# A change to a kernel

A Trainium2 kernel in raw Bass. Each change is traced through the code before it is run; then its result is given, and at the end why.

## The inputs

From the reference program:

~~~python
kernel_name = 'mk_decoder_postln_d1_seqx_r4_e0d5b6'
~~~

The reference program's inputs, by name, type and shape:

~~~text
x: float32 [2, 1024, 256]
ctx_1024: float32 [2, 77, 256]
mask_BxSxS2_ik1: int32 [2, 1024, 77]
L0_attn_Wq: float32 [256, 256]
L0_attn_Wk: float32 [256, 256]
L0_attn_Wv: float32 [256, 256]
L0_xattn_Wq: float32 [256, 256]
L0_xattn_bq: float32 [256]
L0_xattn_Wk: float32 [256, 256]
L0_xattn_bk: float32 [256]
L0_xattn_Wv: float32 [256, 256]
L0_xattn_bv: float32 [256]
L0_xattn_Wo: float32 [256, 256]
L0_xattn_bo: float32 [256]
L0_ffn_Wg: float32 [256, 8]
L0_ffn_bg: float32 [8]
L0_ffn_W1: float32 [8, 256, 512]
L0_ffn_b1: float32 [8, 512]
L0_ffn_W2: float32 [8, 512, 256]
L0_ffn_b2: float32 [8, 256]
L0_ffn_gamma: float32 [256]
L0_ffn_beta: float32 [256]
~~~

## The kernel

This version passes the check below. Parts that the changes do not touch are left out, as marked.

~~~python
from contextlib import ExitStack
import concourse.bass as bass
from concourse import mybir
ALU = mybir.AluOpType
ACT = mybir.ActivationFunctionType
AX_X = mybir.AxisListType.X
F32 = mybir.dt.float32
BF16 = mybir.dt.bfloat16
I32 = mybir.dt.int32
U32 = mybir.dt.uint32
P = 128
B, S, D = 2, 1024, 256
H, HD = 16, 16
SC = 77
NE, F = 8, 512
NT = B * S // P
C2 = D // P
TG = B * S // 512
GH = 4
NG = H // GH
NGRP = B * NG
KT = S // P
UNITS = 2 * NGRP
STEPS = KT * GH
VW = 32
PR = 8
EPS = 1e-5
INV4 = 0.25
MASKED = -4.0e9
MAXROW = 96
KROWS = 98
AHEAD = 5
Q_BLOCKS = ((0, 0, 3), (48, 0, 2), (80, 0, 1))
K_BLOCKS = ((0, 0, 1), (16, 0, 1), (32, 0, 1), (48, 1, 1), (64, 1, 1), (80, 2, 1))
EC = 17
MASK_STEPS = 9
GATE_STEPS = 12
LATE = 17
LOADS = len(Q_BLOCKS) + len(K_BLOCKS)
FC = F // P
def build(nc, t):
    with ExitStack() as ctx:
        def sb(name, shape, dt=F32):
            return ctx.enter_context(nc.sbuf_tensor(name, shape, dt))
        def sem(name):
            return ctx.enter_context(nc.semaphore(name))
        bank = [ctx.enter_context(nc.psum_tensor(f"bank{i}", [P, 512], F32)) for i in range(4, 8)]
        quad = ctx.enter_context(nc.psum_tensor("quad", [P, 4, 512], F32))
        bank = [quad[:, i, :] for i in range(4)] + [b[:, :] for b in bank]
        scratch = {w: nc.dram_tensor(f"{w}_parts", (NGRP, 3, HD, GH * S), BF16, kind="Internal").ap()
# ... lines 51 to 55 left out
        w_in = {n: sb(n, [P, C2, D]) for n in ("wq", "wk", "wv", "cwq", "cwk", "cwv", "cwo")}
# ... lines 57 to 62 left out
        k2T = sb("k2T", [P, 2, B * SC])
# ... lines 64 to 69 left out
        cbq, cbk = sb("cbq", [P, 2]), sb("cbk", [P, 2])
# ... lines 71 to 77 left out
        first = ctx.enter_context(ExitStack())
        def sb1(name, shape, dt=F32):
            return first.enter_context(nc.sbuf_tensor(name, shape, dt))
        xT = sb1("xT", [P, C2, B * S])
        parts = sb1("parts", [P, 3, 3, 512], BF16)
        rest = sb1("rest", [P, 2, 512])
# ... lines 84 to 125 left out
        qk_ready, hi_done, rest_done, mid_done, parts_done = map(sem, ("qk_ready", "hi_done", "rest_done", "mid_done", "parts_done"))
        parts_stored = [sem(f"parts_stored{i}") for i in range(3)]
        v_ready, v_done, v_zeroed = sem("v_ready"), sem("v_done"), sem("v_zeroed")
        ones_set = sem("ones_set")
        stack_loaded = [sem(f"stack_loaded{i}") for i in range(2)]
        vslot_loaded = [sem(f"vslot_loaded{i}") for i in range(2)]
        max_ready, max_taken = sem("max_ready"), sem("max_taken")
        neg_hi, neg_parts, neg_turned, neg_rows = map(sem, ("neg_hi", "neg_parts", "neg_turned", "neg_rows"))
        neg_loaded = sem("neg_loaded")
# ... lines 135 to 138 left out
        cross_ready, k2_done, v2_done = sem("cross_ready"), sem("k2_done"), sem("v2_done")
# ... lines 140 to 144 left out
        o2_ready, o2_recip, o2_done, o2_turned, o2T_done = map(sem, ("o2_ready", "o2_recip", "o2_done", "o2_turned", "o2T_done"))
        y2_ready, y2_done = sem("y2_ready"), sem("y2_done")
        x2_done, x2_turned, x2T_done, x2h_done, x2l_done = map(sem, ("x2_done", "x2_turned", "x2T_done", "x2h_done", "x2l_done"))
        logits_ready, gate_step, gap_done, gap_exp = map(sem, ("logits_ready", "gate_step", "gap_done", "gap_exp"))
        gates_done, gates_turned, gT_done, bias_ready, acc_set = map(sem, ("gates_done", "gates_turned", "gT_done", "bias_ready", "acc_set"))
        w_fetched = [sem("w1_fetched"), sem("w2_fetched")]
        out_done = sem("out_done")
        w_split = sem("w_split")
        h_ready, hid_done, hh_done, hl_done = map(sem, ("h_ready", "hid_done", "hh_done", "hl_done"))
        e_ready, e_added = sem("e_ready"), sem("e_added")
        block = ctx.enter_context(nc.Block())
        QK_JOBS, V_JOBS = 4 * TG, 2 * TG
        def unit_slot(k):
            return (k // 2) % 2
        @block.sync
        def _(sp):
            sp.dma_start(w_in["wq"][:, :, :], t["wqT"].rearrange("(c p) n -> p c n", p=P)).then_inc(loaded["w_loaded"], 16)
            for g in range(TG):
                sp.dma_start(xT[:, :, g * 512:(g + 1) * 512],
                             t["xT"].rearrange("(c p) n -> p c n", p=P)[:, :, g * 512:(g + 1) * 512]).then_inc(xT_loaded[g], 16)
                if g == 0:
                    for n in ("wk", "wv"):
                        sp.dma_start(w_in[n][:, :, :], t[n + "T"].rearrange("(c p) n -> p c n", p=P)).then_inc(loaded["w_loaded"], 16)
                    sp.dma_start(ident[:, :], t["ident"]).then_inc(loaded["const_loaded"], 16)
            late = [(w_in[n][:, :, :], t[n].rearrange("(c p) n -> p c n", p=P)) for n in ("cwq", "cwk", "cwv", "cwo")]
            late += [(ctxT[:, :, :], t["ctxT"].rearrange("(c p) n -> p c n", p=P)),
# ... lines 171 to 177 left out
            with nc.allow_non_contiguous_dma(reason="small bias vectors go over the partitions"):
                for dst, src in late:
                    sp.dma_start(dst, src).then_inc(loaded["x_loaded"], 16)
            sp.dma_start(maski[:, :, :], t["mask"].rearrange("(n p) s -> p n s", p=P)).then_inc(mask_loaded, 16)
            sp.dma_start(xres[:, :, :], t["x"].rearrange("(n p) d -> p n d", p=P)).then_inc(loaded["x_loaded"], 16)
            def store_parts(n):
                g, job = n // 4, n % 4
                w, half, b = "qk"[job // 2], job % 2, g // 2
                sp.wait_ge(parts_done, n + 1)
                for part in range(3):
                    for gg in range(2):
                        layout = {"q": "d (h j s) -> h j d s", "k": "d (j h s) -> h j d s"}[w]
                        dst = scratch[w][b * NG + half * 2 + gg, part, :, :].rearrange(layout, h=2, s=512)[g % 2]
                        sp.dma_start(dst,
                                     parts[gg * 64:gg * 64 + 64, n % 3, part, :]).then_inc(parts_stored[n % 3], 16)
            def load_group(gi, slot):
                for row, part, n in Q_BLOCKS:
                    src = scratch["q"][bass.ds(gi, 1), part:part + n, :, :].rearrange("o r d s -> (o r d) s")
                    sp.dma_start(qstack[slot][row:row + n * HD, :, :, :].rearrange("p h j s -> p (h j s)"), src).then_inc(stack_loaded[slot], 16)
                for row, part, n in K_BLOCKS:
                    src = scratch["k"][bass.ds(gi, 1), part:part + n, :, :].rearrange("o r d s -> (o r d) s")
                    sp.dma_start(kstack[slot][row:row + n * HD, :, :].rearrange("p j s -> p (j s)"), src).then_inc(stack_loaded[slot], 16)
                sp.dma_start(vslot[slot][:, :, :, :].rearrange("p k j c -> p (k j c)"),
                             v_all[:, bass.ds(gi, 1), :, :, :].rearrange("p o k j c -> p (o k j c)")).then_inc(vslot_loaded[slot], 16)
            def load_negmax(rows_done, k1):
                slot, half = unit_slot(k1), k1 % 2
                sp.wait_ge(neg_rows, rows_done)
                for part in range(2):
                    sp.dma_start(qstack[slot][MAXROW + part:MAXROW + part + 1, half, :, :],
                                 negrows[part * 16:part * 16 + 16, k1 % 2, :]).then_inc(neg_loaded, 16)
            for n in range(QK_JOBS):
                store_parts(n)
            for s in range(3):
                sp.wait_ge(parts_stored[s], 96 * len(range(s, QK_JOBS, 3)))
            sp.wait_ge(v_done, V_JOBS)
            load_group(0, 0)
            load_group(1, 1)
            load_negmax(1, 0)
            def sp_unit(it, k, last):
                u = it * 4 + k
                if not (last and k == 3):
                    load_negmax(u + 2, k + 1)
                if k % 2 == 1 and not last:
                    sp.wait_ge(probs_used, u * STEPS + (STEPS + PR))
                    load_group(it * 2 + (k // 2 + 2), unit_slot(k))
            with sp.Fori(0, 3) as it:
                for k in range(4):
                    sp_unit(it, k, False)
            for k in range(4):
                sp_unit(3, k, True)
            def fetch_expert(e):
                sp.dma_start(w1raw[:, :, :], t["w1"][bass.ds(e, 1), :, :].rearrange("o (c p) f -> p (o c) f", p=P)).then_inc(w_fetched[0], 16)
                sp.dma_start(w2raw[:, :, :], t["w2"][bass.ds(e, 1), :, :].rearrange("o (c p) f -> p (o c) f", p=P)).then_inc(w_fetched[1], 16)
            sp.wait_ge(o_normed, UNITS + 1)
            fetch_expert(0)
            with sp.Fori(1, NE) as e:
                sp.wait_ge(w_split, e * 5)
                fetch_expert(e)
            out_v = t["out"].rearrange("(n p) d -> p n d", p=P)
            for n in range(NT):
                sp.wait_ge(out_done, n + 1)
                sp.dma_start(out_v[:, n, :], acc[:, n, :]).then_inc(out_stored, 16)
            sp.wait_ge(out_stored, 16 * NT)
        @block.tensor
        def _(pe):
            def project(g):
                pe.wait_ge(xT_loaded[g], 16)
                for job in range(4):
                    n = 4 * g + job
                    if n == 0:
                        pe.wait_ge(loaded["w_loaded"], 48)
                    if n >= 4:
                        pe.wait_ge(rest_done, n - 3)
                    w = w_in[("wq", "wk")[job // 2]]
                    half = job % 2
                    for c in range(C2):
                        mm = pe.matmul(bank[n % 4], w[:, c, half * P:half * P + P], xT[:, c, g * 512:g * 512 + 512],
                                       start=(c == 0), stop=(c == C2 - 1))
                    mm.then_inc(qk_ready, 1)
                for pair in range(2):
                    m = 2 * g + pair
                    if m >= 2:
                        pe.wait_ge(v_done, m - 1)
                    for i in range(2):
                        tok = g * 512 + (2 * pair + i) * P
                        for c in range(C2):
                            mm = pe.matmul(bank[4 + m % 2][:, i * D:(i + 1) * D], xT[:, c, tok:tok + P], w_in["wv"][:, c, :],
                                           start=(c == 0), stop=(c == C2 - 1))
                    mm.then_inc(v_ready, 1)
            for g in range(TG):
                project(g)
            def max_pair(u, k, p):
                slot, half, j, qt = unit_slot(k), k % 2, p // 4, p % 4
                pe.wait_ge(max_taken, u * 16 + p + 1)
                q = qstack[slot][0:MAXROW, half, j, qt * P:qt * P + P]
                for e in range(2):
                    mm = pe.matmul(bank[2 * (p % 2) + e], q, kstack[slot][0:MAXROW, j, e * 512:e * 512 + 512],
                                   start=True, stop=True)
                mm.then_inc(max_ready, 1)
            def turn_negmax(u, k, first=False):
                if not first:
                    pe.wait_ge(o_normed, u)
                pe.wait_ge(neg_parts, u + 1)
                pe.transpose(bank[7].bitcast(BF16)[0:32, 0:P], negparts[:, k % 2, :], ident16[:, :]).then_inc(neg_turned, 1)
            def scores(u, k, i):
                slot, half, kt, j = unit_slot(k), k % 2, i // 4, i % 4
                pe.wait_ge(probs_ready, u * STEPS + i + 1)
                mm = pe.matmul(bank[4 + i % 2], kstack[slot][0:KROWS, j, kt * P:kt * P + P],
                               qstack[slot][0:KROWS, half, j, :], start=True, stop=True)
                mm.then_inc(scores_ready, 1)
                return mm
            def values(u, k, i):
                slot, kt, j = unit_slot(k), i // 4, i % 4
                pe.wait_ge(probs_ready, u * STEPS + i + 3)
                pe.matmul(bank[6][32 * j:32 * j + VW, :], vslot[slot][:, kt, j, :], probs[:, i % PR, :],
                          start=(kt == 0), stop=(kt == KT - 1), skip_group_check=True).then_inc(probs_used, 1)
            pe.wait_ge(loaded["x_loaded"], 16 * (LATE + 1))
            for half in range(2):
                for c in range(C2):
                    mm = pe.matmul(bank[6][:, half * B * SC:(half + 1) * B * SC], w_in["cwk"][:, c, half * P:half * P + P], ctxT[:, c, :],
                                   start=(c == 0), stop=(c == C2 - 1))
            mm.then_inc(cross_ready, 1)
            for b in range(B):
                for c in range(C2):
                    mm = pe.matmul(bank[7][0:SC, b * D:(b + 1) * D], ctxT[:, c, b * SC:(b + 1) * SC], w_in["cwv"][:, c, :],
                                   start=(c == 0), stop=(c == C2 - 1))
            mm.then_inc(cross_ready, 1)
            pe.wait_ge(k2_done, 1)
            pe.wait_ge(v2_done, 1)
            pe.wait_ge(parts_done, QK_JOBS)
            pe.wait_ge(v_done, V_JOBS)
            pe.wait_ge(ones_set, 3)
            pe.wait_ge(stack_loaded[0], 16 * LOADS)
            for p in range(16):
                max_pair(0, 0, p)
            turn_negmax(0, 0, first=True)
            for p in range(AHEAD):
                max_pair(1, 1, p)
            pe.wait_ge(neg_loaded, 32)
            scores(0, 0, 0)
            scores(0, 0, 1)
            when = {2 * (p - AHEAD): (1, p) for p in range(AHEAD, 16)}
            when.update({22: (2, 0), 25: (2, 1), 27: (2, 2), 29: (2, 3)})
            def unit(it, k, last):
                u = it * 4 + k
                gi2 = it * 2 + k // 2
                for i in range(STEPS):
                    if i == 0:
                        if k % 2 == 0:
                            pe.wait_ge(vslot_loaded[unit_slot(k)], 16 * (it + 1))
                        pe.wait_ge(o_copied, u + 1)
                    values(u, k, i)
                    if i + 2 < STEPS:
                        mm = scores(u, k, i + 2)
                    elif not (last and k == 3):
                        if i + 2 == STEPS:
                            pe.wait_ge(neg_loaded, u * 32 + 64)
                        scores(u + 1, k + 1, i + 2 - STEPS)
                    if i in when:
                        ahead, p = when[i]
                        if not (last and k + ahead > 3):
                            if (ahead, p) == (2, 0) and (k + 2) % 2 == 0:
                                n_load = it + 1 + (1 if k + 2 > 3 else 0)
                                pe.wait_ge(stack_loaded[unit_slot(k + 2)], n_load * 16 * LOADS)
                            max_pair(u + ahead, k + ahead, p)
                    if i == 23 and not (last and k == 3):
                        turn_negmax(u + 1, k + 1)
                if not (last and k + 2 > 3):
                    max_pair(u + 2, k + 2, AHEAD - 1)
                pe.wait_ge(o_copied, u + 2)
                if not (last and k == 3):
                    pe.wait_ge(neg_rows, u + 2)
                else:
                    pe.wait_ge(o_normed, u + 1)
                for qt in range(4):
                    tr = pe.transpose(bank[7][:, qt * P:qt * P + P], outT[:, qt * P:qt * P + P], ident[:, :])
                tr.then_inc(o_turned, 1)
            with pe.Fori(0, 3) as it:
                for k in range(4):
                    unit(it, k, False)
            for k in range(4):
                unit(3, k, True)
            def cross_group(b, tt):
# ... lines 361 to 371 left out
                for half in range(2):
                    for c in range(C2):
                        mm = pe.matmul(bank[6 + half], w_in["cwq"][:, c, half * P:half * P + P], x1T[:, c, :], start=(c == 0), stop=(c == C2 - 1))
                    mm.then_inc(q2_ready, 1)
                pe.wait_ge(q2_done, g * 2 + 2)
                def scores2(i):
                    n = g * 4 + i
                    pe.wait_ge(s2_taken, n + 1)
                    for e in range(4):
                        mm = pe.matmul(bank[e][:, 0:4 * SC], q2T[:, e // 2, i * P:i * P + P],
                                       kbd[:, bass.ds(b, 1), e // 2, 4 * (e % 2):4 * (e % 2) + 4, :].rearrange("p o h s -> p (o h s)"),
                                       start=True, stop=True)
                    mm.then_inc(s2_ready, 1)
                def values2(i):
                    n = g * 4 + i
# ... lines 387 to 398 left out
                    for h in range(H):
                        mm = pe.matmul(bank[6][:, h * (HD + 1):(h + 1) * (HD + 1)], pT[:, i % 2, h, :],
                                       v2[:, bass.ds(b, 1), h, :].rearrange("p o c -> p (o c)"), start=True, stop=True)
                    mm.then_inc(o2_ready, 1)
                def project2(i):
                    n = g * 4 + i
                    pe.wait_ge(o2_done, n + 2)
                    pe.wait_ge(y2_done, n + 1)
                    for c in range(C2):
                        tr = pe.transpose(bank[7][:, c * P:c * P + P], o2[:, i % 2, c * P:c * P + P], ident[:, :])
                    tr.then_inc(o2_turned, 1)
                    pe.wait_ge(o2T_done, n + 1)
                    for c in range(C2):
                        mm = pe.matmul(bank[7][:, D:2 * D], o2T[:, c, :], w_in["cwo"][:, c, :], start=(c == 0), stop=(c == C2 - 1))
                    mm.then_inc(y2_ready, 1)
                scores2(0)
                for i in range(4):
# ... lines 416 to 426 left out
            with pe.Fori(0, TG) as g:
# ... lines 428 to 433 left out
                for i in range(4):
                    for c in range(C2):
                        mm = pe.matmul(bank[6][:, i * NE:(i + 1) * NE], x2T[:, c, i * P:i * P + P], wg[:, c, :], start=(c == 0), stop=(c == C2 - 1))
                mm.then_inc(logits_ready, 1)
                pe.wait_ge(gates_done, g + 1)
                for i in range(4):
# ... lines 440 to 442 left out
                for i in range(4):
                    mm = pe.matmul(bank[i // 2][:, (i % 2) * D:(i % 2 + 1) * D], gT[:, i, :], b2[:, :], start=True, stop=True)
                mm.then_inc(bias_ready, 1)
                pe.wait_ge(acc_set, g * 4 + 4)
                pe.wait_ge(x2l_done, g * 2 + 2)
            def hidden(e, eo, g):
                n = (e * 2 + eo) * TG + g
                if g == 0:
                    pe.wait_ge(w_split, (e * 2 + eo) * 5 + 5)
                (wh, wl), tok = w1[eo], slice(g * 512, g * 512 + 512)
                for fc in range(FC):
                    pe.wait_ge(hid_done, n * FC + fc + 1)
                    terms = [(w, x, c) for c in range(C2) for w, x in ((wh, x2h), (wh, x2l), (wl, x2h))]
                    for k, (w, x, c) in enumerate(terms):
                        mm = pe.matmul(bank[fc], w[:, c, fc * P:fc * P + P], x[:, c, tok], start=(k == 0), stop=(k == len(terms) - 1))
                    mm.then_inc(h_ready, 1)
            def output(e, eo, g):
                n = (e * 2 + eo) * TG + g
                wh, wl = w2[eo]
                pe.wait_ge(hl_done, n * FC + 2 * FC)
                for i in range(4):
                    pe.wait_ge(e_added, n * 4 + i + 1)
                    terms = [(a, w, fc) for fc in range(FC) for a, w in ((hh, wh), (hl, wh), (hh, wl))]
                    for k, (a, w, fc) in enumerate(terms):
                        mm = pe.matmul(bank[4 + i][:, 0:D], a[:, g % 2, fc, i * P:i * P + P], w[:, fc, :], start=(k == 0), stop=(k == len(terms) - 1))
                    mm.then_inc(e_ready, 1)
            def expert_pair(e, last):
                for k in range(2 * TG):
                    if k < 2 * TG - 1:
                        hidden(e, (k + 1) // TG, (k + 1) % TG)
                    elif not last:
                        hidden(e + 1, 0, 0)
                    output(e, k // TG, k % TG)
            hidden(0, 0, 0)
            with pe.Fori(0, NE // 2 - 1) as e:
                expert_pair(e, False)
            expert_pair(NE // 2 - 1, True)
        @block.vector
        def _(dve):
            def split(n):
                hi, mid, low = (parts[:, n % 3, i, :] for i in range(3))
                dve.wait_ge(hi_done, n + 1)
                dve.tensor_tensor(rest[:, n % 2, :], bank[n % 4], hi, ALU.subtract).then_inc(rest_done, 1)
                dve.wait_ge(rest_done, n + 1)
                dve.tensor_copy(mid, rest[:, n % 2, :]).then_inc(mid_done, 1)
                dve.wait_ge(mid_done, n + 1)
                dve.tensor_tensor(low, rest[:, n % 2, :], mid, ALU.subtract).then_inc(parts_done, 1)
            for n in range(QK_JOBS):
                split(n)
            dve.wait_ge(cross_ready, 2)
            dve.tensor_tensor(v2[:, :, :, 0:HD].rearrange("p b h d -> p b h d"),
                              bank[7][0:SC, :].rearrange("p (b h d) -> p b h d", b=B, d=HD),
                              rows["cbv"][0:SC, :].rearrange("p (o h d) -> p o h d", o=1, d=HD).to_broadcast([SC, B, H, HD]),
                              ALU.add).then_inc(v2_done, 1)
            def reduce_max(u, k, p):
                dve.wait_ge(max_ready, u * 16 + p + 1)
                dve.tensor_reduce(rowmax[:, k % 2, p:p + 1], quad[:, 2 * (p % 2):2 * (p % 2) + 2, :].rearrange("p a n -> p (a n)"),
                                  AX_X, ALU.max).then_inc(max_taken, 1)
            def negate(u, k):
                m, hi, low = rowmax[:, k % 2, :], negparts[:, k % 2, 0:16], negparts[:, k % 2, 16:32]
                dve.wait_ge(max_taken, u * 16 + 18)
                dve.tensor_scalar(hi, m, -1.0, None, ALU.mult).then_inc(neg_hi, 1)
                dve.wait_ge(neg_hi, u + 1)
                dve.scalar_tensor_tensor(low, m, -1.0, hi, ALU.mult, ALU.subtract).then_inc(neg_parts, 1)
                dve.wait_ge(neg_turned, u + 1)
                dve.tensor_copy(negrows[:, k % 2, :], bank[7].bitcast(BF16)[0:32, 0:P]).then_inc(neg_rows, 1)
            for p in range(16):
                reduce_max(0, 0, p)
            negate(0, 0)
            for p in range(AHEAD):
                reduce_max(1, 1, p)
            def unit(it, k, last):
                u = it * 4 + k
                if not (last and k == 3):
                    for p in range(AHEAD, 16):
                        reduce_max(u + 1, k + 1, p)
                    negate(u + 1, k + 1)
                if not (last and k + 2 > 3):
                    for p in range(AHEAD):
                        reduce_max(u + 2, k + 2, p)
                sums = bank[7].rearrange("p (q j c) -> p q j c", q=4, c=VW)
                dve.wait_ge(o_turned, u + 2)
                dve.reciprocal(rden[:, :].rearrange("p (q j) -> p q j", q=4), sums[:, :, :, HD]).then_inc(o_recip, 1)
                dve.wait_ge(o_recip, u + 1)
                inv = rden[:, :].rearrange("p (q j o) -> p q j o", q=4, o=1).to_broadcast([P, 4, GH, HD])
                dst = attn[:, bass.ds(it, 1), k, :, :].rearrange("p o q (j d) -> p (o q) j d", d=HD)
                dve.tensor_tensor(dst, sums[:, :, :, 0:HD], inv, ALU.mult).then_inc(o_normed, 1)
            with dve.Fori(0, 3) as it:
                for k in range(4):
# ... lines 532 to 535 left out
            def link(ins):
                ins.then_inc(chain, 1)
                links[0] += 1
                dve.wait_ge(chain, links[0])
# ... lines 540 to 568 left out
            def norm_tile(out, n, src=xres):
                return dve.tensor_scalar(out, src[:, bass.ds(n, 1), :].rearrange("p o d -> p (o d)"),
                                         lnv[:, MEAN, bass.ds(n, 1)], lnv[:, RSTD, bass.ds(n, 1)], ALU.subtract, ALU.mult)
            def cross_group(b, tt):
# ... lines 573 to 576 left out
                def take(i):
                    n = g * 4 + i
                    dve.wait_ge(s2_ready, n + 1)
                    dve.wait_ge(p2_turned, n * 4 + 4)
                    dve.tensor_tensor(sc2[:, i % 2, :, :].rearrange("p (e h) s -> p e h s", e=4),
                                      quad[:, :, 0:4 * SC].rearrange("p e (h s) -> p e h s", s=SC),
                                      keep[:, bass.ds(n, 1), :].rearrange("p o (u s) -> p o u s", u=1).to_broadcast([P, 4, 4, SC]),
                                      ALU.mult).then_inc(s2_taken, 1)
                def rowmax2(i):
                    n = g * 4 + i
                    dve.wait_ge(s2_filled, n + 1)
                    dve.tensor_reduce(max2[:, i % 2, :], sc2[:, i % 2, :, :], AX_X, ALU.max).then_inc(s2_max, 1)
                def copy_turned(i):
                    n = g * 4 + i
                    dve.wait_ge(o2_ready, n + 1)
                    for q in (1, 3):
                        dve.wait_ge(p2_turned, n * 4 + q + 1 + 8)
                        dve.tensor_copy(pT[:, i % 2, 4 * q:4 * q + 4, :].rearrange("p h q -> p (h q)"), bank[5][0:SC, :]).then_inc(pT_dve, 1)
                def normalise2(i):
                    n = g * 4 + i
                    dve.wait_ge(o2_ready, n + 3)
                    o = bank[6][:, 0:H * (HD + 1)].rearrange("p (h c) -> p h c", c=HD + 1)
                    dve.reciprocal(rden2[:, :], o[:, :, HD]).then_inc(o2_recip, 1)
                    dve.wait_ge(o2_recip, n + 1)
                    dve.tensor_tensor(o2[:, i % 2, :].rearrange("p (h d) -> p h d", d=HD), o[:, :, 0:HD],
                                      rden2[:, :].rearrange("p (h o) -> p h o", o=1).to_broadcast([P, H, HD]), ALU.mult).then_inc(o2_done, 1)
                def residual2(i):
                    n = g * 4 + i
                    dve.wait_ge(y2_ready, n + 1)
                    dve.wait_ge(x1b_done, g + 2)
                    dve.tensor_tensor(xres[:, bass.ds(n, 1), :].rearrange("p o d -> p (o d)"), bank[7][:, D:2 * D], x1b[:, i, :],
                                      ALU.add).then_inc(y2_done, 1)
# ... lines 609 to 628 left out
            with dve.Fori(0, TG) as g:
# ... lines 630 to 632 left out
                for c in range(C2):
                    dve.wait_ge(x2h_done, g * 2 + c + 1)
                    dve.tensor_tensor(x2l[:, c, bass.ds(g * 512, 512)], bank[4 + c], x2h[:, c, bass.ds(g * 512, 512)],
                                      ALU.subtract).then_inc(x2l_done, 1)
                steps = [0]
                def step(ins):
                    ins.then_inc(gate_step, 1)
                    steps[0] += 1
                    dve.wait_ge(gate_step, g * GATE_STEPS + steps[0])
# ... lines 642 to 648 left out
                step(mx)
                dve.tensor_tensor(gw[:, :, 0], top[:, :, 1], top[:, :, 0], ALU.subtract).then_inc(gap_done, 1)
                for i in range(4):
                    mx = dve.max_index(topi[:, i, :], top[:, i, :], logits[:, i, :])
# ... lines 653 to 672 left out
                assert steps[0] == GATE_STEPS
            dve.wait_ge(gates_done, TG)
            dve.wait_ge(acc_set, NT)
            def split_hidden(e, eo, g):
                n = (e * 2 + eo) * TG + g
                for fc in range(FC):
                    m = n * FC + fc
                    dve.wait_ge(hid_done, m + FC + 1)
                    if fc == 0:
                        dve.wait_ge(e_ready, n * 4 + (EC - 4))
                    dve.tensor_copy(hh[:, g % 2, fc, :], hid[:, fc, :]).then_inc(hh_done, 1)
                    dve.wait_ge(hh_done, m + 1)
                    dve.tensor_tensor(hl[:, g % 2, fc, :], hid[:, fc, :], hh[:, g % 2, fc, :], ALU.subtract).then_inc(hl_done, 1)
            def add_expert(e, eo, g):
                n = (e * 2 + eo) * TG + g
                for i in range(4):
                    dve.wait_ge(e_ready, n * 4 + (i + 1 + EC))
                    if i == 0:
                        dve.wait_ge(e_added, n * 4 + 4)
                    dve.scalar_tensor_tensor(acc[:, g * 4 + i, :], bank[4 + i][:, 0:D],
                                             gates[:, g * 4 + i, bass.ds(e * 2 + eo, 1)], acc[:, g * 4 + i, :],
                                             ALU.mult, ALU.add).then_inc(e_added, 1)
            def expert_pair(e, last):
                for k in range(2 * TG):
                    if k < 2 * TG - 1:
                        split_hidden(e, (k + 1) // TG, (k + 1) % TG)
                    elif not last:
                        split_hidden(e + 1, 0, 0)
                    add_expert(e, k // TG, k % TG)
# ... lines 702 to 704 left out
            expert_pair(NE // 2 - 1, True)
            dve.wait_ge(e_added, 4 * NE * TG + 4)
            for n in range(NT):
                bn = dve.bn_stats(stats[:, n, :], acc[:, n, :])
# ... lines 709 to 714 left out
                link(dve.tensor_tensor(acc[:, n, :], acc[:, n, :], xres[:, n, :], ALU.add))
                link(dve.bn_stats(stats[:, n, :], acc[:, n, :]))
            moments()
            for n in range(NT):
                dve.tensor_scalar(acc[:, n, :], acc[:, n, :], lnv[:, MEAN, n:n + 1], lnv[:, RSTD, n:n + 1],
                                  ALU.subtract, ALU.mult).then_inc(out_done, 1)
        @block.scalar
        def _(act):
            def high(n):
                act.wait_ge(qk_ready, n + 1)
                if n >= 3:
                    act.wait_ge(parts_stored[n % 3], 96 * (n // 3))
                act.activation(parts[:, n % 3, 0, :], bank[n % 4], ACT.Copy).then_inc(hi_done, 1)
            def keep_values(m):
                act.wait_ge(v_ready, m + 1)
                g, pair = m // 2, m % 2
                for i in range(2):
                    tile = 4 * g + 2 * pair + i
                    b, kt = tile // KT, tile % KT
                    cp = act.activation(v_all[:, b * NG:(b + 1) * NG, kt, :, 0:HD],
                                        bank[4 + m % 2][:, i * D:(i + 1) * D].rearrange("p (g j d) -> p g j d", g=NG, d=HD), ACT.Copy)
                cp.then_inc(v_done, 1)
            act.wait_ge(v_zeroed, 2)
            for g in range(TG):
                for job in range(4):
                    high(4 * g + job)
                keep_values(2 * g)
                keep_values(2 * g + 1)
            act.wait_ge(cross_ready, 1)
            for half in range(2):
                cp = act.activation(k2T[:, half, :], bank[6][:, half * B * SC:(half + 1) * B * SC], ACT.Identity, bias=cbk[:, half:half + 1])
            cp.then_inc(k2_done, 1)
            def exps(u, k, i):
                n = u * STEPS + i
                act.wait_ge(scores_ready, n + 1)
                act.wait_ge(probs_used, n + 1)
                act.activation(probs[:, i % PR, :], bank[4 + i % 2], ACT.Exp, scale=INV4).then_inc(probs_ready, 1)
            def unit(it, k):
                u = it * 4 + k
                for i in range(STEPS):
                    exps(u, k, i)
                act.wait_ge(probs_used, u * STEPS + STEPS + PR)
                act.wait_ge(o_turned, u + 1)
                act.activation(outT[:, :], bank[6], ACT.Copy).then_inc(o_copied, 1)
            with act.Fori(0, 4) as it:
                for k in range(4):
                    unit(it, k)
            def root(k):
                act.wait_ge(root_wanted, k)
                act.activation(lnv[:, 5, :], lnv[:, 1, :], ACT.Sqrt).then_inc(root_done, 1)
            root(1)
            def cross_group(b, tt):
                g = b * 2 + tt
                for c in range(C2):
                    act.wait_ge(x1_turned, g * 2 + c + 1)
                    act.activation(x1T[:, c, :], bank[4 + c], ACT.Copy).then_inc(x1T_done, 1)
                for half in range(2):
                    act.wait_ge(q2_ready, g * 2 + half + 1)
                    act.activation(q2T[:, half, :], bank[6 + half], ACT.Identity, bias=cbq[:, half:half + 1]).then_inc(q2_done, 1)
                def exp2(i):
                    n = g * 4 + i
                    act.wait_ge(s2_shifted, n + 1)
                    act.activation(sc2[:, i % 2, :, :], sc2[:, i % 2, :, :], ACT.Exp, scale=INV4).then_inc(p2_done, 1)
                def copy_turned(i):
                    n = g * 4 + i
                    act.wait_ge(o2_ready, n + 1)
                    for q in (0, 2):
                        act.wait_ge(p2_turned, n * 4 + q + 1 + 8)
                        act.activation(pT[:, i % 2, 4 * q:4 * q + 4, :].rearrange("p h q -> p (h q)"), bank[4][0:SC, :], ACT.Copy).then_inc(pT_act, 1)
                def copy_o(i):
                    n = g * 4 + i
                    act.wait_ge(o2_turned, n + 1)
                    act.activation(o2T[:, :, :].rearrange("p c q -> p (c q)"), bank[7][:, 0:D], ACT.Copy).then_inc(o2T_done, 1)
                exp2(0)
                for i in range(4):
# ... lines 790 to 799 left out
            with act.Fori(0, TG) as g:
                for c in range(C2):
                    act.wait_ge(x2_turned, g * 2 + c + 2)
                    act.activation(x2T[:, c, :], bank[4 + c], ACT.Copy).then_inc(x2T_done, 1)
                    act.activation(x2h[:, c, bass.ds(g * 512, 512)], bank[4 + c], ACT.Copy).then_inc(x2h_done, 1)
                act.wait_ge(gap_done, g + 1)
                act.activation(gw[:, :, 1], gw[:, :, 0], ACT.Exp).then_inc(gap_exp, 1)
            def relu(e, eo, g):
                n = (e * 2 + eo) * TG + g
                for fc in range(FC):
                    m = n * FC + fc
                    act.wait_ge(h_ready, m + 1)
                    act.wait_ge(hl_done, m + 1)
                    if g == 0 and fc == 0:
                        act.wait_ge(w_split, (e * 2 + eo) * 5 + 5)
                    act.activation(hid[:, fc, :], bank[fc], ACT.Relu, bias=b1e[:, eo, fc:fc + 1]).then_inc(hid_done, 1)
            with act.Fori(0, NE // 2) as e:
                for eo in range(2):
# ... lines 818 to 822 left out
        def _(pool):
            pool.memset(v_all[:, :, :, :, HD:HD + 1], 1.0).then_inc(v_zeroed, 1)
            pool.wait_ge(v_zeroed, 1)
            pool.memset(v_all[:, :, :, :, HD + 1:VW], 0.0).then_inc(v_zeroed, 1)
            pool.wait_ge(v_zeroed, 2)
            for i in range(2):
# ... lines 829 to 846 left out
            def step(ins):
                ins.then_inc(mask_step, 1)
                count[0] += 1
                pool.wait_ge(mask_step, count[0])
# ... lines 851 to 855 left out
            step(pool.tensor_scalar(keep[:, :, :], keep[:, :, :], 1.0, None, ALU.add))
            pool.wait_ge(k2_done, 1)
            for b in range(B):
                for half in range(2):
# ... lines 860 to 863 left out
            def cross_group(b, tt):
# ... lines 865 to 869 left out
                for i in range(4):
                    n = g * 4 + i
                    sc = sc2[:, i % 2, :, :]
                    pool.wait_ge(s2_taken, n + 2)
                    pool.tensor_tensor(sc, sc, fill[:, bass.ds(n, 1), :].to_broadcast([P, H, SC]), ALU.add).then_inc(s2_filled, 1)
                    pool.wait_ge(s2_max, n + 1)
                    pool.tensor_tensor(sc, sc, max2[:, i % 2, :].rearrange("p (h o) -> p h o", o=1).to_broadcast([P, H, SC]),
                                       ALU.subtract).then_inc(s2_shifted, 1)
            with pool.Fori(0, B) as b:
                for tt in range(2):
                    cross_group(b, tt)
            def split_weights(e, eo):
                m = e * 2 + eo
                pool.wait_ge(e_ready, m * 16 + (EC - 16))
                for k, (raw, w) in enumerate(((w1raw, w1), (w2raw, w2))):
                    pool.wait_ge(w_fetched[k], m * 16 + 16)
                    pool.tensor_tensor(w[eo][0][:, :, :], raw[:, :, :], one[:, :].rearrange("p (a b) -> p a b", a=1).to_broadcast(list(raw.shape)), ALU.mult).then_inc(w_split, 1)
                    if k == 0:
                        pool.tensor_copy(b1e[:, eo, :].rearrange("p (o c) -> p o c", o=1), b1[:, bass.ds(m, 1), :]).then_inc(w_split, 1)
                    pool.wait_ge(w_split, m * 5 + (2, 4)[k])
                    pool.tensor_tensor(w[eo][1][:, :, :], raw[:, :, :], w[eo][0][:, :, :], ALU.subtract).then_inc(w_split, 1)
            with pool.Fori(0, NE // 2) as e:
                for eo in range(2):
                    split_weights(e, eo)
def kernel(**inputs):
# ... lines 895 to 898 left out
    def a(name):
        return np.ascontiguousarray(inputs[name])
    arrays = {
# ... lines 902 to 912 left out
        "iota8": np.tile(np.arange(NE, dtype=np.float32), (P, 1)),
    }
    nc = bacc.Bacc("TRN2", target_bir_lowering=False, num_devices=1)
    t = {n: nc.dram_tensor(f"in_{n}", a.shape, mybir.dt.from_np(a.dtype), kind="ExternalInput").ap() for n, a in arrays.items()}
    t["out"] = nc.dram_tensor("out_y", (B * S, D), F32, kind="ExternalOutput").ap()
# ... lines 918 to 921 left out
~~~

## The check

Each version is built for the chip and then run in the instruction-level simulator with its race detector on. The run must end, and the outputs must be finite and agree with the reference within bounds. A version can fail by a data race, a semaphore race, a deadlock, NaN or inf, wrong values, a read of memory that it has not written, or a refusal by the build. The simulator fills memory that was never written with NaN and refuses most reads of bytes that still belong to an earlier tile.

## Change 1, to the kernel above

~~~diff
--- before.py
+++ after.py
@@ -29,7 +29,7 @@
 MASKED = -4.0e9
 MAXROW = 96
 KROWS = 98
-AHEAD = 5
+AHEAD = 6
 Q_BLOCKS = ((0, 0, 3), (48, 0, 2), (80, 0, 1))
 K_BLOCKS = ((0, 0, 1), (16, 0, 1), (32, 0, 1), (48, 1, 1), (64, 1, 1), (80, 2, 1))
 EC = 17
@@ -154,6 +154,8 @@
         e_ready, e_added = sem("e_ready"), sem("e_added")
         block = ctx.enter_context(nc.Block())
         QK_JOBS, V_JOBS = 4 * TG, 2 * TG
+        QK_BANK = [4 + n % 2 for n in range(QK_JOBS)]
+        V_BANK = [6 + m % 2 for m in range(V_JOBS)]
         def unit_slot(k):
             return (k // 2) % 2
         @block.sync
@@ -205,14 +207,19 @@
                 for part in range(2):
                     sp.dma_start(qstack[slot][MAXROW + part:MAXROW + part + 1, half, :, :],
                                  negrows[part * 16:part * 16 + 16, k1 % 2, :]).then_inc(neg_loaded, 16)
-            for n in range(QK_JOBS):
+            for n in range(8):
                 store_parts(n)
-            for s in range(3):
-                sp.wait_ge(parts_stored[s], 96 * len(range(s, QK_JOBS, 3)))
-            sp.wait_ge(v_done, V_JOBS)
+            for i in range(3):
+                sp.wait_ge(parts_stored[i], 96 * len(range(i, 8, 3)))
+            sp.wait_ge(v_done, 4)
             load_group(0, 0)
             load_group(1, 1)
+            for n in range(8, QK_JOBS):
+                store_parts(n)
             load_negmax(1, 0)
+            for i in range(3):
+                sp.wait_ge(parts_stored[i], 96 * len(range(i, QK_JOBS, 3)))
+            sp.wait_ge(v_done, V_JOBS)
             def sp_unit(it, k, last):
                 u = it * 4 + k
                 if not (last and k == 3):
@@ -240,32 +247,32 @@
             sp.wait_ge(out_stored, 16 * NT)
         @block.tensor
         def _(pe):
-            def project(g):
+            def project(g, between=lambda: None):
                 pe.wait_ge(xT_loaded[g], 16)
                 for job in range(4):
+                    between()
                     n = 4 * g + job
                     if n == 0:
                         pe.wait_ge(loaded["w_loaded"], 48)
-                    if n >= 4:
-                        pe.wait_ge(rest_done, n - 3)
+                    if n >= 2:
+                        pe.wait_ge(rest_done, n - 1)
                     w = w_in[("wq", "wk")[job // 2]]
                     half = job % 2
                     for c in range(C2):
-                        mm = pe.matmul(bank[n % 4], w[:, c, half * P:half * P + P], xT[:, c, g * 512:g * 512 + 512],
+                        mm = pe.matmul(bank[QK_BANK[n]], w[:, c, half * P:half * P + P], xT[:, c, g * 512:g * 512 + 512],
                                        start=(c == 0), stop=(c == C2 - 1))
                     mm.then_inc(qk_ready, 1)
                 for pair in range(2):
+                    between()
                     m = 2 * g + pair
                     if m >= 2:
                         pe.wait_ge(v_done, m - 1)
                     for i in range(2):
                         tok = g * 512 + (2 * pair + i) * P
                         for c in range(C2):
-                            mm = pe.matmul(bank[4 + m % 2][:, i * D:(i + 1) * D], xT[:, c, tok:tok + P], w_in["wv"][:, c, :],
+                            mm = pe.matmul(bank[V_BANK[m]][:, i * D:(i + 1) * D], xT[:, c, tok:tok + P], w_in["wv"][:, c, :],
                                            start=(c == 0), stop=(c == C2 - 1))
                     mm.then_inc(v_ready, 1)
-            for g in range(TG):
-                project(g)
             def max_pair(u, k, p):
                 slot, half, j, qt = unit_slot(k), k % 2, p // 4, p % 4
                 pe.wait_ge(max_taken, u * 16 + p + 1)
@@ -291,6 +298,9 @@
                 pe.wait_ge(probs_ready, u * STEPS + i + 3)
                 pe.matmul(bank[6][32 * j:32 * j + VW, :], vslot[slot][:, kt, j, :], probs[:, i % PR, :],
                           start=(kt == 0), stop=(kt == KT - 1), skip_group_check=True).then_inc(probs_used, 1)
+            for g in range(TG - 1):
+                project(g)
+            pe.wait_ge(v_done, V_JOBS - 2)
             pe.wait_ge(loaded["x_loaded"], 16 * (LATE + 1))
             for half in range(2):
                 for c in range(C2):
@@ -304,44 +314,60 @@
             mm.then_inc(cross_ready, 1)
             pe.wait_ge(k2_done, 1)
             pe.wait_ge(v2_done, 1)
-            pe.wait_ge(parts_done, QK_JOBS)
-            pe.wait_ge(v_done, V_JOBS)
             pe.wait_ge(ones_set, 3)
             pe.wait_ge(stack_loaded[0], 16 * LOADS)
-            for p in range(16):
-                max_pair(0, 0, p)
-            turn_negmax(0, 0, first=True)
-            for p in range(AHEAD):
-                max_pair(1, 1, p)
+            early = [(0, p) for p in range(16)] + [(1, p) for p in range(AHEAD)]
+            slices = [early[i * 3:i * 3 + 3] for i in range(6)] + [early[18:]]
+            def next_pairs():
+                for u, p in slices.pop(0):
+                    if (u, p) == (1, 0):
+                        turn_negmax(0, 0, first=True)
+                    max_pair(u, u, p)
+            project(TG - 1, next_pairs)
+            next_pairs()
+            pe.wait_ge(v_done, V_JOBS)
+            pe.wait_ge(parts_done, QK_JOBS)
             pe.wait_ge(neg_loaded, 32)
             scores(0, 0, 0)
             scores(0, 0, 1)
-            when = {2 * (p - AHEAD): (1, p) for p in range(AHEAD, 16)}
-            when.update({22: (2, 0), 25: (2, 1), 27: (2, 2), 29: (2, 3)})
+            pairs = [(1, p) for p in range(AHEAD, 16)] + [(2, p) for p in range(AHEAD - 1)]
+            when = [pairs[2 * m:2 * m + 2] for m in range(KT)]
+            TURN = 6
             def unit(it, k, last):
                 u = it * 4 + k
-                gi2 = it * 2 + k // 2
-                for i in range(STEPS):
-                    if i == 0:
+                def ahead(i):
+                    if i < STEPS:
+                        scores(u, k, i)
+                    elif not (last and k == 3):
+                        if i == STEPS:
+                            pe.wait_ge(neg_loaded, u * 32 + 64)
+                        scores(u + 1, k + 1, i - STEPS)
+                def pair(a, p):
+                    if last and k + a > 3:
+                        return
+                    if (a, p) == (2, 0) and k % 2 == 0:
+                        n_load = it + 1 + (1 if k + 2 > 3 else 0)
+                        pe.wait_ge(stack_loaded[unit_slot(k + 2)], n_load * 16 * LOADS)
+                    max_pair(u + a, k + a, p)
+                def heads(m):
+                    if m == 0:
                         if k % 2 == 0:
                             pe.wait_ge(vslot_loaded[unit_slot(k)], 16 * (it + 1))
                         pe.wait_ge(o_copied, u + 1)
-                    values(u, k, i)
-                    if i + 2 < STEPS:
-                        mm = scores(u, k, i + 2)
-                    elif not (last and k == 3):
-                        if i + 2 == STEPS:
-                            pe.wait_ge(neg_loaded, u * 32 + 64)
-                        scores(u + 1, k + 1, i + 2 - STEPS)
-                    if i in when:
-                        ahead, p = when[i]
-                        if not (last and k + ahead > 3):
-                            if (ahead, p) == (2, 0) and (k + 2) % 2 == 0:
-                                n_load = it + 1 + (1 if k + 2 > 3 else 0)
-                                pe.wait_ge(stack_loaded[unit_slot(k + 2)], n_load * 16 * LOADS)
-                            max_pair(u + ahead, k + ahead, p)
-                    if i == 23 and not (last and k == 3):
+                    for j in range(GH):
+                        values(u, k, GH * m + j)
+                for m in range(KT):
+                    ahead(4 * m + 2)
+                    ahead(4 * m + 3)
+                    if m == TURN and not (last and k == 3):
                         turn_negmax(u + 1, k + 1)
+                    if m:
+                        heads(m - 1)
+                    for e in range(2):
+                        if e < len(when[m]):
+                            pair(*when[m][e])
+                        ahead(4 * m + 4 + e)
+                heads(KT - 1)
                 if not (last and k + 2 > 3):
                     max_pair(u + 2, k + 2, AHEAD - 1)
                 pe.wait_ge(o_copied, u + 2)
@@ -487,7 +513,7 @@
                 dve.tensor_copy(mid, rest[:, n % 2, :]).then_inc(mid_done, 1)
                 dve.wait_ge(mid_done, n + 1)
                 dve.tensor_tensor(low, rest[:, n % 2, :], mid, ALU.subtract).then_inc(parts_done, 1)
-            for n in range(QK_JOBS):
+            for n in range(QK_JOBS - 4):
                 split(n)
             dve.wait_ge(cross_ready, 2)
             dve.tensor_tensor(v2[:, :, :, 0:HD].rearrange("p b h d -> p b h d"),
@@ -506,11 +532,14 @@
                 dve.scalar_tensor_tensor(low, m, -1.0, hi, ALU.mult, ALU.subtract).then_inc(neg_parts, 1)
                 dve.wait_ge(neg_turned, u + 1)
                 dve.tensor_copy(negrows[:, k % 2, :], bank[7].bitcast(BF16)[0:32, 0:P]).then_inc(neg_rows, 1)
-            for p in range(16):
-                reduce_max(0, 0, p)
-            negate(0, 0)
-            for p in range(AHEAD):
-                reduce_max(1, 1, p)
+            early = [(0, p) for p in range(16)] + [(1, p) for p in range(AHEAD)]
+            for i in range(7):
+                for u, p in (early[i * 3:i * 3 + 3] if i < 6 else early[18:]):
+                    if (u, p) == (1, 0):
+                        negate(0, 0)
+                    reduce_max(u, u, p)
+                if i < 4:
+                    split(QK_JOBS - 4 + i)
             def unit(it, k, last):
                 u = it * 4 + k
                 if not (last and k == 3):
@@ -732,7 +761,7 @@
                     tile = 4 * g + 2 * pair + i
                     b, kt = tile // KT, tile % KT
                     cp = act.activation(v_all[:, b * NG:(b + 1) * NG, kt, :, 0:HD],
-                                        bank[4 + m % 2][:, i * D:(i + 1) * D].rearrange("p (g j d) -> p g j d", g=NG, d=HD), ACT.Copy)
+                                        bank[V_BANK[m]][:, i * D:(i + 1) * D].rearrange("p (g j d) -> p g j d", g=NG, d=HD), ACT.Copy)
                 cp.then_inc(v_done, 1)
             act.wait_ge(v_zeroed, 2)
             for g in range(TG):
~~~

### Trace

1. The diff in order.
 - `AHEAD` goes from 5 to 6.
 - New tables: `QK_BANK = [4 + n % 2 ...]` gives PSUM banks 4 and 5, and `V_BANK = [6 + m % 2 ...]` gives banks 6 and 7.
 - SP: `store_parts` is split into jobs 0..7 and 8..15. The two `load_group` calls move between them, with waits on `parts_stored` and `v_done`.
 - PE `project`: it gets a `between` hook. The q/k projection now goes to `bank[QK_BANK[n]]` and the v projection to `bank[V_BANK[m]]`. The wait becomes `rest_done, n - 1` for n >= 2.
 - PE start: three `project` calls, the cross projections, then `project(TG - 1, next_pairs)` with max pairs sliced in.
 - PE `unit`: scores, values and max pairs are reordered in blocks of four, with `TURN = 6`.
 - DVE: `split` runs for 12 jobs, then four more are interleaved with `reduce_max`.
 - ACT: `keep_values` reads `bank[V_BANK[m]]`.

2. Bank reuse by the projections. Is bank 4 or 5 overwritten before its consumer is done? Job 2 waits `rest_done >= 1`, job 3 waits 2, and job 15 waits 14. Job n-2 had the same bank, and `rest_done` reaches n-1 once `split(n-2)` has subtracted. As a count this fits a two-bank rotation, provided that ACT and DVE read the same bank that PE writes.

3. Do they? The PE line is now `pe.matmul(bank[QK_BANK[n]], ...)`. The consumers are `act.activation(parts[:, n % 3, 0, :], bank[n % 4], ACT.Copy).then_inc(hi_done, 1)` in `high`, and `dve.tensor_tensor(rest[:, n % 2, :], bank[n % 4], hi, ALU.subtract).then_inc(rest_done, 1)` in `split`. Neither line has a hunk. The ACT hunk touches only the source in `keep_values`. The DVE hunk starts at the `mid` copy, below the subtraction, and alters only the loop bound.
 Concretely, job 0 is written to bank 4 and read from bank 0. Job 1 is written to 5 and read from 1. Job 2 is written to 4 and read from 2. Job 15 is written to 5 and read from 3. No job matches.

4. Could the omitted hunks hide an edit? The hunk headers settle it. After the PE hunk `-304,44 +314,60` the offset is 26, and the next header is `-487 +513`, also 26. After `-506,11 +532,14` it is 29, and the ACT header is `-732 +761`, also 29. So both consumer lines are unchanged.

5. Does anything write banks 0..3 before `high(0)`? These banks are `quad[:, i, :]`.
 - PE: its printed program starts with definitions and then `project(0)`, which writes 4..7 only. The cross projections write `bank[6]` and `bank[7]`. The first writer of the quad is `max_pair(0, 0, 0)`, which comes after `stack_loaded[0]`.
 - DVE: its program begins with `split`; no line stands before it.
 - ACT: it begins with `high` behind `v_zeroed`.
 - Pool and DMA: the Trainium skill's PSUM page says that neither reaches PSUM.
 `high(0)` waits only for `qk_ready >= 1` and so reads all 512 columns of bank 0 unwritten. In the simulator that memory holds NaN.

6. Is the read merely wasted? No. `parts[:, 0, 0, :]` takes the copy, `rest` takes bank 0 minus it, and `mid` and `low` follow. `store_parts(0)` sends them to `scratch["q"]`, and `load_group(0, 0)` puts them in `qstack`. Every score of group 0 would rest on it. Jobs 1..3 do the same on banks 1..3, also unwritten.

7. Could a deadlock come earlier? `high(0)` needs `xT_loaded[0]`, the weights, and one projection. PE increments `qk_ready` after job 0 with no wait beyond those loads, so the read is reached.

8. Now the last four jobs, is there also a race? `project(3, next_pairs)` issues three max pairs before each job. `max_pair` p writes banks `2 * (p % 2) + e`, that is 0..3. `high(12)` reads bank 0 after `qk_ready >= 13`. PE goes on at once with pairs 3..5, whose `max_taken` waits hang on DVE's reductions. DVE's order is reduce 0..2, `split(12)`, then reduce 3..5. Pair 3 writes banks 2 and 3, and pair 4 writes banks 0 and 1 after waiting for `max_taken` 5. With the wait `u * 16 + p + 1`, that value's base increments are set in unprinted lines, so the exact lag is not decided here. In any case `high(13)` reads bank 1, which is also a target of the max pairs, and no semaphore was made for that pairing. A bank conflict is therefore possible, but far later than step 5.

9. The group-0 loads: `load_group(0, 0)` and `load_group(1, 1)` need only batch 0. Jobs 0..7 are g = 0, 1, so b = 0, and `v_done >= 4` covers four pairs of 256 tokens, which is 1024. `parts_stored` counts for 8 jobs: slots 0, 1, 2 get 3, 3, 2 jobs, with 96 each (6 DMAs of 16). This closes.
 Does SP then meet a wait cycle? PE's `stack_loaded[0]` wait needs only jobs 0..7 and `v_done >= 4`, both supplied by `project(0)` and `project(1)`. This closes too.

10. Slices: `early` has 16 + 6 = 22 entries. Six slices of three use 18, and the last holds 4. There are four job calls, two pair calls and one final call: seven pops. DVE walks the same seven slices with splits after the first four. The order agrees.

11. `unit` order: `pairs` has 10 + 5 = 15 entries, so `when` has seven pairs and one single, and the last pair is `max_pair(u + 2, k + 2, 5)`. DVE reduces p = 6..15 of u+1 and then 0..5 of u+2, which is the same sequence. `turn_negmax` at m = 6 comes after 12 pairs, beyond the 10 of unit u+1 but with (2,0) and (2,1) already issued. DVE's `negate` waits `max_taken >= u * 16 + 18` before the later reductions, and two pair buffers are free by then, so no block shows.
 `ident`, `negrows` and `outT` gain no new operand form.

12. Weighing. The new two-bank rotation, the DMA split and the pair order hold in their printed counts. The fault that is certain on every schedule is the first job's consumer: ACT reads bank 0 while PE wrote bank 4, and nothing has written bank 0 by then. NaN would spread from it if the run went on, and the bank overlap of step 8 comes later still. The forecast is a failure at the first `high`, as a read of never-written PSUM. The nearest alternative is that the same event is reported as NaN.

Verdict before the run: it reads memory that it has not written, or goes out of bounds (chance of passing: 2 in 100).

### Result

The version read memory that it had not written, or went out of bounds.

~~~text
RuntimeError: Attempt to read data for psum tensor quad (id: 5) accessed memory that's uninitialized
~~~

## Trying a fix

Steps 3 and 5 found it: the refused tensor `quad` holds banks 0..3, which `high` and `split` read as `bank[n % 4]`. Both need `QK_BANK[n]`. The change's new order also needs `k2_done` before `project(TG - 1)`, and `neg_rows` before bank 7's last projection.

~~~diff
--- before.py
+++ after.py
@@ -268,4 +268,6 @@
                     if m >= 2:
                         pe.wait_ge(v_done, m - 1)
+                    if m == V_JOBS - 1:
+                        pe.wait_ge(neg_rows, 1)
                     for i in range(2):
                         tok = g * 512 + (2 * pair + i) * P
@@ -509,5 +511,5 @@
                 hi, mid, low = (parts[:, n % 3, i, :] for i in range(3))
                 dve.wait_ge(hi_done, n + 1)
-                dve.tensor_tensor(rest[:, n % 2, :], bank[n % 4], hi, ALU.subtract).then_inc(rest_done, 1)
+                dve.tensor_tensor(rest[:, n % 2, :], bank[QK_BANK[n]], hi, ALU.subtract).then_inc(rest_done, 1)
                 dve.wait_ge(rest_done, n + 1)
                 dve.tensor_copy(mid, rest[:, n % 2, :]).then_inc(mid_done, 1)
@@ -754,5 +756,5 @@
                 if n >= 3:
                     act.wait_ge(parts_stored[n % 3], 96 * (n // 3))
-                act.activation(parts[:, n % 3, 0, :], bank[n % 4], ACT.Copy).then_inc(hi_done, 1)
+                act.activation(parts[:, n % 3, 0, :], bank[QK_BANK[n]], ACT.Copy).then_inc(hi_done, 1)
             def keep_values(m):
                 act.wait_ge(v_ready, m + 1)
@@ -766,12 +768,13 @@
             act.wait_ge(v_zeroed, 2)
             for g in range(TG):
+                if g == TG - 1:
+                    act.wait_ge(cross_ready, 1)
+                    for half in range(2):
+                        cp = act.activation(k2T[:, half, :], bank[6][:, half * B * SC:(half + 1) * B * SC], ACT.Identity, bias=cbk[:, half:half + 1])
+                    cp.then_inc(k2_done, 1)
                 for job in range(4):
                     high(4 * g + job)
                 keep_values(2 * g)
                 keep_values(2 * g + 1)
-            act.wait_ge(cross_ready, 1)
-            for half in range(2):
-                cp = act.activation(k2T[:, half, :], bank[6][:, half * B * SC:(half + 1) * B * SC], ACT.Identity, bias=cbk[:, half:half + 1])
-            cp.then_inc(k2_done, 1)
             def exps(u, k, i):
                 n = u * STEPS + i
~~~

Both readers now follow the writer's bank. Copying `k2T` before `high(12)` breaks a hidden cycle: PE waits for `k2_done`, while ACT waits for `qk_ready` 13. The `neg_rows` wait keeps projection 7 off bank 7 until `negrows` is copied; DVE needs nothing later from PE for it. The remaining risk is SBUF sharing in left-out lines, likely between the region of `xT` and buffers that are now filled earlier. A pass is more likely than not. Chance of passing: 72 in 100.

The patched version passed the check.

The run confirms the patched version as a whole, though not on a chip. Neither the `k2T` move nor the `neg_rows` wait was tested alone: no run showed the deadlock or the bank 7 hazard, both of which were read from the code. The patch cures the fault. The forecast's remark on SBUF sharing was a guess at left-out lines.

## Why change 1 failed

The rule comes from the code and the message: producer and consumers of a job must index the same bank, and the simulator refuses a read of uninitialised PSUM. In the kernel before the change, the two consumer lines were right because PE also wrote `bank[n % 4]`.

By the code alone, two more rules apply. A wait must not precede the work that its own signal needs: PE waited for `k2_done` before the projections that ACT had to consume first. A bank must also not be rewritten before its last reader is done: v job 7 writes bank 7, and its `v_done` 6 does not cover the `negrows` copy.

A chip would not be spared (not run): the Trainium skill's PSUM page says PSUM keeps what earlier kernels left, so `parts` would hold unrelated data. Scores would not be reached in the failing version, because of the deadlock.

The trace in hindsight. The forecast was right. Step 3 decided it, with step 5 showing that nothing had written banks 0..3.

Step 8, "A bank conflict is therefore possible", and step 12, "the bank overlap of step 8 comes later still", are false for the failing version. PE waits for `k2_done` 1 before `project(TG - 1, next_pairs)`. ACT increments it only after `high(15)`, which needs `qk_ready` 16, while PE has given 12. PE and ACT would block there, so the interleaved pairs are never reached (no run showed this). The trace missed this deadlock; the patched version removes it by copying `k2T` before the last group. It also lacks step 8's overlap: its consumers read banks 4 and 5, the max pairs use banks 0 to 3.

The trace also missed bank 7. `turn_negmax(0, 0, first=True)` falls in the sixth slice, just before v job 7 writes that bank, and nothing made that write wait for the `negrows` copy.

Step 6's "Every score of group 0 would rest on it" is too wide: `store_parts(0)` fills only query half 0 (`[g % 2]`), and half 1 comes from job 4, which reads bank 0 as well.

Step 4's conclusion holds, but equal offsets alone would not rule out a replacement of equal length; it holds because no printed hunk contains the two consumer lines.

To carry over. When a change moves a producer to another buffer, check that every consumer of that job, on each engine, reads the same buffer. Here ACT and DVE kept `n % 4` while PE moved to `QK_BANK[n]`. When it also moves work across a wait, recheck each engine's order for a cycle, and each reused bank for a reader that is not yet done.
